# Splitting the DRAM side of the HWDGE transfers into two or four outer rows, across the edge passes of a GNN kernel

A Trainium2 kernel in raw Bass, reviewed for correctness before it was run.

## The reference

~~~python
import numpy as np
import jax
import jax.numpy as jnp
def _softmax(x, axis=-1):
    return jax.nn.softmax(x, axis=axis)
def _gelu(x):
    return jax.nn.gelu(x, approximate=True)
def _silu(x):
    return jax.nn.silu(x)
def _sigmoid(x):
    return jax.nn.sigmoid(x)
def _layernorm(x, axis=-1, eps=1e-05):
    m = jnp.mean(x, axis=axis, keepdims=True)
    v = jnp.var(x, axis=axis, keepdims=True)
    return (x - m) / jnp.sqrt(v + eps)
def _scatter_add(tgt, idx, src, axis=0):
    return tgt.at[idx].add(src)
def _segment_sum(src, seg, n):
    return jax.ops.segment_sum(src, seg, n)
kernel_name = 'mk_gnn_resnorm_d4_gnn_r8_0df0b2'
def setup_inputs(seed: int=0):
    np.random.seed(seed)
    _w = jnp.asarray
    def _rec_inputs():
        import jax
        import jax.numpy as jnp
        _gk = jax.random.key(seed)
        x = -0.0001006 + 1 * jax.random.normal(jax.random.fold_in(_gk, 1), (12500, 48), jnp.float32)
        src = jax.random.randint(jax.random.fold_in(_gk, 2), (400000,), 0, 12500, jnp.int32)
        dst = jax.random.randint(jax.random.fold_in(_gk, 3), (400000,), 0, 12500, jnp.int32)
        _o = jnp.argsort(dst, stable=True)
        src = src[_o]
        dst = dst[_o]
        edge_attr_32 = 0.000189758 + 1.00013 * jax.random.normal(jax.random.fold_in(_gk, 13), (400000, 32), jnp.float32)
        edge_attr_40 = jax.random.uniform(jax.random.fold_in(_gk, 14), (400000, 40), jnp.float32, 0.0, 1)
        edge_weight = jax.random.uniform(jax.random.fold_in(_gk, 16), (400000,), jnp.float32, 0.0, 6.99999)
        node_type_119 = jax.random.randint(jax.random.fold_in(_gk, 17), (12500,), 0, 119, jnp.int32)
        node_vec = jax.random.uniform(jax.random.fold_in(_gk, 18), (12500,), jnp.float32, 0.0, 1.49999)
        return (x, src, dst, edge_attr_32, edge_attr_40, edge_weight, node_type_119, node_vec)
    x, src, dst, edge_attr_32, edge_attr_40, edge_weight, node_type_119, node_vec = _rec_inputs()
    def _L0_gnn_setup():
        import jax, jax.numpy as jnp
        import numpy as np
        N_NODES = 12500
        key = jax.random.key(seed)
        k1, k2, k3, k4, k5, k6 = jax.random.split(key, 6)
        node_dim, edge_dim, hidden = (48, 32, 128)
        E = 200000
        x = jax.random.normal(k1, (N_NODES, node_dim), dtype=jnp.float32)
        edge_index = jax.random.randint(k2, (2, E), 0, N_NODES, dtype=jnp.int64)
        edge_attr = jax.random.normal(k3, (E, edge_dim), dtype=jnp.float32)
        in_dim = 2 * node_dim + edge_dim
        s1 = 1.0 / np.sqrt(in_dim)
        s2 = 1.0 / np.sqrt(hidden)
        W1 = jax.random.uniform(k4, (in_dim, hidden), minval=-s1, maxval=s1, dtype=jnp.float32)
        b1 = jax.random.uniform(k5, (hidden,), minval=-s1, maxval=s1, dtype=jnp.float32)
        W2 = jax.random.uniform(k6, (hidden, node_dim), minval=-s2, maxval=s2, dtype=jnp.float32)
        b2 = jnp.zeros((node_dim,), dtype=jnp.float32)
        return {'x': x, 'edge_index': edge_index, 'edge_attr': edge_attr, 'W1': W1, 'b1': b1, 'W2': W2, 'b2': b2}
    _L0_gnn_all = _L0_gnn_setup()
    _L0_gnn_in = {k: v for k, v in _L0_gnn_all.items() if k in ('W1', 'b1', 'W2', 'b2')}
    del _L0_gnn_all
    def _L1_gnn_setup():
        import jax, jax.numpy as jnp
        import numpy as np
        N_NODES = 6250
        N_EDGES = 200000
        D_IN = 48
        D_OUT = 48
        key = jax.random.key(seed)
        k1, k2, k3, k4 = jax.random.split(key, 4)
        features = jax.random.normal(k1, (N_NODES, D_IN), dtype=jnp.float32)
        src = jax.random.randint(k2, (N_EDGES,), 0, N_NODES, dtype=jnp.int64)
        dst = jax.random.randint(k3, (N_EDGES,), 0, N_NODES, dtype=jnp.int64)
        std = np.sqrt(2.0 / (D_IN + D_OUT))
        W = jax.random.normal(k4, (D_OUT, D_IN), dtype=jnp.float32) * std
        b = jnp.zeros((D_OUT,), dtype=jnp.float32)
        return {'features': features, 'src': src, 'dst': dst, 'W': W, 'b': b}
    _L1_gnn_all = _L1_gnn_setup()
    _L1_gnn_in = {k: v for k, v in _L1_gnn_all.items() if k in ('W', 'b')}
    del _L1_gnn_all
    def _L2_gnn_setup():
        import jax, jax.numpy as jnp
        import numpy as np
        N_NODES = 12500
        N_EDGES = 200000
        IN_F = 48
        OUT_F = 48
        key = jax.random.key(seed)
        k1, k2, k3, k4 = jax.random.split(key, 4)
        x = jax.random.normal(k1, (N_NODES, IN_F), dtype=jnp.float32)
        edge_index = jax.random.randint(k2, (2, N_EDGES), 0, N_NODES, dtype=jnp.int32)
        bound = 1.0 / np.sqrt(IN_F)
        W = jax.random.uniform(k3, (OUT_F, IN_F), minval=-bound, maxval=bound, dtype=jnp.float32)
        b = jax.random.uniform(k4, (OUT_F,), minval=-bound, maxval=bound, dtype=jnp.float32)
        return {'x': x, 'edge_index': edge_index, 'W': W, 'b': b}
    _L2_gnn_all = _L2_gnn_setup()
    _L2_gnn_in = {k: v for k, v in _L2_gnn_all.items() if k in ('W', 'b')}
    del _L2_gnn_all
    def _L3_gnn_setup():
        import jax, jax.numpy as jnp
        import numpy as np
        CUTOFF = 6.0
        LN_EPS = 1e-05
        key = jax.random.key(seed)
        ks = jax.random.split(key, 16)
        N, E, H, R, NEL, G = (6250, 100000, 48, 40, 119, 32)
        inp = {'h': jax.random.normal(ks[0], (N, H), jnp.float32), 'edge_index': jax.random.randint(ks[1], (2, E), 0, N, jnp.int64), 'edge_attr': jax.random.uniform(ks[2], (E, R), jnp.float32), 'distances': jax.random.uniform(ks[3], (E,), jnp.float32) * 7.0, 'atom_z': jax.random.randint(ks[4], (N,), 0, NEL, jnp.int64), 'node_mult': jax.random.uniform(ks[5], (N,), jnp.float32) + 0.5, 'batch': jnp.zeros((N,), jnp.int64), 'W1': jax.random.normal(ks[6], (H, R), jnp.float32) / np.sqrt(R), 'b1': jax.random.normal(ks[7], (H,), jnp.float32) * 0.01, 'W2': jax.random.normal(ks[8], (H, H), jnp.float32) / np.sqrt(H), 'b2': jax.random.normal(ks[9], (H,), jnp.float32) * 0.01, 'emb': jax.random.normal(ks[10], (NEL, G), jnp.float32) * 0.01, 'adaptW': jax.random.normal(ks[11], (G, G), jnp.float32) * 0.01, 'gamma': jnp.ones((H,), jnp.float32), 'beta': jnp.zeros((H,), jnp.float32)}
        return inp
    _L3_gnn_all = _L3_gnn_setup()
    _L3_gnn_in = {k: v for k, v in _L3_gnn_all.items() if k in ('W1', 'b1', 'W2', 'b2', 'emb', 'adaptW', 'gamma', 'beta')}
    del _L3_gnn_all
    return {'x': x, 'src': src, 'dst': dst, 'edge_attr_32': edge_attr_32, 'edge_attr_40': edge_attr_40, 'edge_weight': edge_weight, 'node_type_119': node_type_119, 'node_vec': node_vec, 'L0_gnn_W1': _L0_gnn_in['W1'], 'L0_gnn_b1': _L0_gnn_in['b1'], 'L0_gnn_W2': _L0_gnn_in['W2'], 'L0_gnn_b2': _L0_gnn_in['b2'], 'L1_gnn_W': _L1_gnn_in['W'], 'L1_gnn_b': _L1_gnn_in['b'], 'L2_gnn_W': _L2_gnn_in['W'], 'L2_gnn_b': _L2_gnn_in['b'], 'L3_gnn_W1': _L3_gnn_in['W1'], 'L3_gnn_b1': _L3_gnn_in['b1'], 'L3_gnn_W2': _L3_gnn_in['W2'], 'L3_gnn_b2': _L3_gnn_in['b2'], 'L3_gnn_emb': _L3_gnn_in['emb'], 'L3_gnn_adaptW': _L3_gnn_in['adaptW'], 'L3_gnn_gamma': _L3_gnn_in['gamma'], 'L3_gnn_beta': _L3_gnn_in['beta']}
def reference(x, src, dst, edge_attr_32, edge_attr_40, edge_weight, node_type_119, node_vec, L0_gnn_W1, L0_gnn_b1, L0_gnn_W2, L0_gnn_b2, L1_gnn_W, L1_gnn_b, L2_gnn_W, L2_gnn_b, L3_gnn_W1, L3_gnn_b1, L3_gnn_W2, L3_gnn_b2, L3_gnn_emb, L3_gnn_adaptW, L3_gnn_gamma, L3_gnn_beta):
    import jax
    import jax.numpy as jnp
    def _L0_gnn_ref(x, edge_index, edge_attr, W1, b1, W2, b2):
        import jax, jax.numpy as jnp
        import numpy as np
        N_NODES = 12500
        src, dst = (edge_index[0], edge_index[1])
        x_i = x[dst]
        x_j = x[src]
        tmp = jnp.concatenate([x_i, x_j, edge_attr], axis=1)
        h = jax.nn.relu(tmp @ W1 + b1)
        msg = h @ W2 + b2
        out = jax.ops.segment_sum(msg, dst, num_segments=N_NODES)
        return out
    def _L1_gnn_ref(features, src, dst, W, b):
        import jax, jax.numpy as jnp
        import numpy as np
        N_NODES = 6250
        N_EDGES = 200000
        D_IN = 48
        D_OUT = 48
        n = features.shape[0]
        ones = jnp.ones(src.shape[0], dtype=features.dtype)
        out_deg = jax.ops.segment_sum(ones, src, num_segments=n)
        in_deg = jax.ops.segment_sum(ones, dst, num_segments=n)
        ci = jax.lax.rsqrt(jnp.maximum(out_deg, 1.0))
        cj = jax.lax.rsqrt(jnp.maximum(in_deg, 1.0))
        msg = features[src] * ci[src][:, None]
        agg = jax.ops.segment_sum(msg, dst, num_segments=n) * cj[:, None]
        h = jnp.where(in_deg[:, None] > 0, agg, features)
        out = jax.nn.relu(h @ W.T + b)
        return out
    def _L2_gnn_ref(x, edge_index, W, b):
        import jax, jax.numpy as jnp
        import numpy as np
        N_NODES = 12500
        N_EDGES = 200000
        IN_F = 48
        OUT_F = 48
        row, col = (edge_index[0], edge_index[1])
        n = x.shape[0]
        deg = jnp.bincount(row, length=n).astype(x.dtype)
        deg_inv_sqrt = jnp.where(deg > 0, jax.lax.rsqrt(jnp.where(deg > 0, deg, 1.0)), 0.0)
        norm = deg_inv_sqrt[row] * deg_inv_sqrt[col]
        msg = norm[:, None] * x[col]
        agg = jax.ops.segment_sum(msg, row, num_segments=n)
        out = agg @ W.T + b
        return jax.nn.relu(out)
    def _L3_gnn_ref(h, edge_index, edge_attr, distances, atom_z, node_mult, batch, W1, b1, W2, b2, emb, adaptW, gamma, beta):
        import jax, jax.numpy as jnp
        import numpy as np
        CUTOFF = 6.0
        LN_EPS = 1e-05
        src, dst = (edge_index[0], edge_index[1])
        N = h.shape[0]
        gate = jax.nn.silu(edge_attr @ W1.T + b1) @ W2.T + b2
        ei = emb[atom_z[src]]
        ej = emb[atom_z[dst]]
        adapt_logit = jnp.sum(ei * (ej @ adaptW.T), axis=-1, keepdims=True)
        gate = gate + adapt_logit
        cw = jnp.where(distances < CUTOFF, 0.5 * (jnp.cos(jnp.pi * distances / CUTOFF) + 1.0), 0.0)
        mj = node_mult[dst]
        msg = gate * h[dst] * (cw * mj)[:, None]
        agg = jax.ops.segment_sum(msg, src, num_segments=N)
        tot = jax.ops.segment_sum(mj, src, num_segments=N)
        agg = agg / jnp.clip(tot, 1e-08, None)[:, None]
        x = h + agg
        mu = jnp.mean(x, axis=-1, keepdims=True)
        var = jnp.mean(jnp.square(x - mu), axis=-1, keepdims=True)
        return (x - mu) / jnp.sqrt(var + LN_EPS) * gamma + beta
    edge_index = jnp.stack([src, dst])
    batch0 = jnp.zeros((12500,), jnp.int32)
    x = _layernorm(x + _L0_gnn_ref(x, edge_index, edge_attr_32, L0_gnn_W1, L0_gnn_b1, L0_gnn_W2, L0_gnn_b2), axis=-1)
    x = _layernorm(x + _L1_gnn_ref(x, src, dst, L1_gnn_W, L1_gnn_b), axis=-1)
    x = _layernorm(x + _L2_gnn_ref(x, edge_index, L2_gnn_W, L2_gnn_b), axis=-1)
    x = _layernorm(x + _L3_gnn_ref(x, edge_index, edge_attr_40, edge_weight, node_type_119, node_vec, batch0, L3_gnn_W1, L3_gnn_b1, L3_gnn_W2, L3_gnn_b2, L3_gnn_emb, L3_gnn_adaptW, L3_gnn_gamma, L3_gnn_beta), axis=-1)
    return x
_drawn_inputs = setup_inputs
def setup_inputs(seed=0):
    import zlib
    import numpy as np
    out = dict(_drawn_inputs(seed))
    spreads = {'L0_gnn_b2': (0.0, 0.1),
     'L1_gnn_b': (0.0, 0.1),
     'L3_gnn_gamma': (1.0, 0.2),
     'L3_gnn_beta': (0.0, 0.1)}
    factors = {'edge_attr_40': 5.424,
     'edge_weight': 4.697,
     'node_vec': 7.341,
     'L3_gnn_b1': 64.0,
     'L3_gnn_b2': 64.0,
     'L3_gnn_emb': 64.0,
     'L3_gnn_adaptW': 64.0}
    for name, (base, spread) in spreads.items():
        noise = np.random.default_rng([zlib.crc32(name.encode()), seed]).standard_normal(out[name].shape)
        drawn = base * np.exp(spread * noise) if base else spread * noise
        out[name] = jnp.asarray(drawn.astype(out[name].dtype))
    for name, factor in factors.items():
        out[name] = (out[name] * factor).astype(out[name].dtype)
    return out
~~~

## The kernel before

This version passed the check below.

Parts that the change does not touch are left out, as marked.

~~~python
import concourse.bass as bass
from concourse import mybir
from concourse.alu_op_type import AluOpType as ALU
from contextlib import ExitStack
import math
F32, BF16, F16, I32, I16 = mybir.dt.float32, mybir.dt.bfloat16, mybir.dt.float16, mybir.dt.int32, mybir.dt.int16
ACT = mybir.ActivationFunctionType
AX = mybir.AxisListType.X
ds = bass.ds
P = 128
CT = 5
NCH = 5
GT = CT * NCH
WN = 32
SPLIT = 3
WK = SPLIT * WN
WD = 6
SC = 3
ST = SC * CT
DT = GT - ST
GE = GT * P
CE = CT * P
F = 48
H0 = 128
EA, EB = 32, 40
NTYPE, G = 119, 32
BW = H0 + G
YW = F + G
F2 = 2 * F
LOW = 4096.0
BUILT = 5
MW = F + 1
CUTOFF = 6.0
LN_EPS = 1e-5
BANK = 512
AHEAD = 3
ROUND_BIT = 512
GROUPS = (40, 28, 20, 15, 12, 10)
PARTS = len(GROUPS)
OW = MW + 1
RB = (10, 10, 10, 10)
LINE = 16
RT = sum(RB)
RUN = 10
# ... lines 45 to 65 left out
        assert P * self.TT < 1 << 24 and max(self.steps) <= P
        self.HB = self.NB // 2
        assert self.NB % 2 == 0 and self.HB * WD <= BANK and DT * WD <= P
        self.ND = -(-self.NP // WD)
        self.CB = max(k for k in range(1, 8) if self.NB % k == 0)
        self.NC = self.NB // self.CB
def links(eng, sem, base=0):
    count = [0]
    def link(ins):
        count[0] += 1
        ins.then_inc(sem, 1)
        eng.wait_ge(sem, base + count[0])
    return link
def bc(ap, shape):
    return ap.to_broadcast(shape)
def gnn(nc, a, out):
    pl = Plan(*a["size"])
    N, E, NT, NG, NB, NP = pl.N, pl.E, pl.NT, pl.NG, pl.NB, pl.NP
    def dram(name, shape, dt=F32):
        return nc.dram_tensor(name, shape, dt, kind="Internal").ap()
    d = dict(
        ids16=dram("ids16", [1, E], I16),
        meta=dram("meta", [NG, NCH + 1], I32),
        meta1=dram("meta1", [NG, DT + 1], I32),
        atab=dram("atab", [NP, H0]),
        btab=dram("btab", [NP, BW]),
        esrc=dram("esrc", [P, NT, G]),
        degs=dram("degs", [NB, P]),
        y1=dram("y1", [NP, F]),
        ptab=dram("ptab", [NP, G]),
        y2=dram("y2", [NP, SPLIT, YW], BF16),
# ... lines 97 to 103 left out
    with ctx:
        def sb(name, shape, dt=F32):
            return ctx.enter_context(nc.sbuf_tensor(name, shape, dt))
# ... lines 107 to 124 left out
        ps = ctx.enter_context(nc.psum_tensor("ps", [P, 8 * BANK], F32))
        with nc.sbuf_tensor("degrow", [1, NP], F32) as degrow:
# ... lines 127 to 131 left out
        with ExitStack() as dense:
            def tile(name, shape, dt):
                return dense.enter_context(nc.sbuf_tensor(name, shape, dt))
# ... lines 135 to 145 left out
class Stage:
# ... lines 147 to 155 left out
    def sb(self, name, shape, dt=F32):
        return self.ctx.enter_context(self.nc.sbuf_tensor(f"{self.name}_{name}", shape, dt))
    def sem(self, name):
        self.sems.append(self.nc.alloc_semaphore(f"{self.name}_{name}"))
# ... lines 160 to 162 left out
def prologue(nc, pl, a, d, r, ps):
    NT, NG, E, NB = pl.NT, pl.NG, pl.E, pl.NB
    M = NCH + 1
    CB, NC = pl.CB, pl.NC
    CN = CB * P
    KX = 65
    HALVES = [(0, (CB + 1) // 2), ((CB + 1) // 2, CB)]
    bank = ps[:, :].rearrange("p (b c) -> p b c", c=BANK)
    with Stage(nc, "pro") as s:
# ... lines 172 to 321 left out
        def _(act):
# ... lines 323 to 336 left out
            for c in range(NC):
# ... lines 338 to 343 left out
                for h, (first, end) in enumerate(HALVES):
                    act.wait_ge(mm, c * 2 + h + 1)
                    copy(sta[:, k, first:end, :], bank[:, first:end, 0:H0], ACT.Copy)
                    copy(stb[:, k, first:end, :], bank[:, first:end, H0:H0 + BW], ACT.Copy)
                    copy(stp[:, k, first:end, :], bank[:, first:end, 2 * H0 + G:2 * H0 + 2 * G], ACT.Copy).then_inc(taken, 1)
                act.wait_ge(taken, c * 2 + 2)
                act.dma_start(d["btab"][rows, :].rearrange("(b p) h -> p b h", p=P), stb[:, k, :, :]).then_inc(b_out[k], 16)
                act.dma_start(d["atab"][rows, :].rearrange("(b p) h -> p b h", p=P), sta[:, k, :, :]).then_inc(a_out[k], 16)
                act.dma_start(d["ptab"][rows, :].rearrange("(b p) h -> p b h", p=P), stp[:, k, :, :]).then_inc(p_out[k], 16)
                if c + 2 < NC:
                    load(c + 2)
# ... lines 355 to 358 left out
def load_group(eng, who, pl, r, g):
# ... lines 360 to 371 left out
    return v[0:NCH], v[NCH], v[NCH + 1], v[NCH + 2]
def window_at(nc, pl, start, k):
    return nc.s_assert_within(start + k * WN, 0, pl.NP - WN,
                              skip_runtime_bounds_check_because="windows start WN * rounds before the end at the latest")
def chunk_cols(c):
    return slice(c * CT, (c + 1) * CT)
def chunk_edges(c):
    return slice(c * CE, (c + 1) * CE)
def pass0(nc, pl, a, d, r, ps):
    NG, NB, NT = pl.NG, pl.NB, pl.NT
# ... lines 382 to 386 left out
    KW = WN + EA
    SET = NCH * H0
    with Stage(nc, "l0") as s:
# ... lines 390 to 423 left out
        acc_ready = s.sem("acc_ready")
        acc_added = s.sem("acc_added")
        hs_ready = s.sem("hs_ready")
        hs_sum = s.sem("hs_sum")
        hist_free, hist_copied, hist_out, self_hist = (s.sem(k) for k in ("hist_free", "hist_copied", "hist_out", "self_hist"))
        sd_used = s.sem("sd_used")
        win_used = s.sem("win_used")
        self_nid, self_rel, self_sd = (s.sem(k) for k in ("self_nid", "self_rel", "self_sd"))
        block = s.block()
        @block.sync
        def _(sp):
            with sp.Fori(0, NG) as g:
                starts, rounds, before, _last = load_group(sp, "sp", pl, r, g)
                sp.wait_ge(sd_used, g + 1)
                sp.nop(nofuse=True)
                sp.dma_start(dstb[:, ds((g % 2) * GE, GE)], d["ids16"][0:1, ds(g * GE, GE)].to_broadcast([WN, GE])).then_inc(dstb_in, 16)
                for c in range(NCH):
                    t0 = g * GT + c * CT
                    sp.wait_ge(hid_ready, g * NCH + c + 1)
                    sp.nop(nofuse=True)
                    sp.dma_start(sd[:, chunk_cols(c), :], a["sd"][:, ds(t0, CT), :]).then_inc(sd_in[c], 16)
                sp.wait_ge(dstb_in, (g + 1) * 16)
                sp.wait_ge(wz, 1)
                sp.nop(nofuse=True)
                with sp.Fori(0, rounds) as k:
                    w = before + k
                    sp.wait_ge(win_used, w + 1)
                    sp.nop(nofuse=True)
                    for c in range(NCH):
                        sp.dma_start(rhs[0:WN, ds(rhs_set(w, k) * SET + c * H0, H0)],
                                     d["atab"][ds(window_at(nc, pl, starts[c], k), WN), :]).then_inc(win_in, 16)
                    sp.wait_ge(win_in, (w + 1) * 16 * NCH)
                    sp.nop(nofuse=True)
            sp.wait_ge(sd_used, NG + 1)
            sp.dma_start(dstb[:, (NG % 2) * GE:(NG % 2 + 1) * GE], d["ids16"][0:1, (NG - 1) * GE:NG * GE].to_broadcast([WN, GE])).then_inc(dstb_in, 16)
            sp.wait_ge(dstb_in, (NG + 1) * 16)
            with sp.Fori(NG - 1, NG) as g:
                _starts, _rounds, _before, last = load_group(sp, "sp", pl, r, g)
                sp.wait_ge(acc_added, last * (2 * NCH) + (2 * NCH + 1))
                sp.nop(nofuse=True)
            sp.dma_start(d["degs"].rearrange("(o b) p -> o (b p)", o=1), degrow[:, :]).then_inc(deg_out, 16)
            sp.wait_ge(deg_out, 16)
        @block.gpsimd
        def _(pool):
            with pool.Fori(0, NG) as g:
                for c in range(NCH):
                    pool.wait_ge(sd_in[c], (g + 1) * 16)
                    pool.wait_ge(hid_ready, g * NCH + c + 1)
                    pool.wait_ge(est[c], (g + 1) * 16)
                    pool.nop(nofuse=True)
                    for t in range(c * CT, (c + 1) * CT):
                        pool.indirect_dma_start(rows[:, t, :], None, d["btab"], bass.IndirectOffsetOnAxis(
                            ap=sd[:, t, 0:1], axis=0)).then_inc(gat[c], 16)
        @block.vector
        def _(dve):
# ... lines 479 to 490 left out
            def one_hot(g, c):
                v.tensor_tensor(lhs[0:WN, chunk_edges(c)], bc(nid[:, c:c + 1], [WN, CE]), dstb[:, ds((g % 2) * GE + c * CE, CE)], ALU.is_equal).then_inc(oht_ready, 1)
            def first_nodes(g):
                base = r["basef"][0:WN, ds(g, 1), :]
                v.tensor_scalar(nid[:, :], base.rearrange("p o c -> p (o c)"), r["iota_p"][0:WN, :], None, ALU.add).then_inc(self_nid, 1)
            first_nodes(0)
            dve.wait_ge(self_nid, 1)
            dve.wait_ge(dstb_in, 16)
            for c in range(AHEAD):
                one_hot(0, c)
            for part in range(PARTS):
              with dve.Fori(pl.begin[part], pl.begin[part] + GROUPS[part]) as g:
                starts, rounds, before, last = load_group(dve, "dve", pl, r, g)
                base = r["basef"][:, ds(g, 1), :]
                for c in range(NCH):
                    dve.wait_ge(sd_in[c], (g + 1) * 16)
                v.tensor_copy(dcolf[:, :], sd[:, :, 1]).then_inc(self_sd, 1)
                v.tensor_scalar(slo[:, :], sd[:, :, 0], 127, None, ALU.bitwise_and).then_inc(self_sd, 1)
                v.tensor_scalar(shi[:, :], sd[:, :, 0], 7, None, ALU.arith_shift_right).then_inc(self_sd, 1)
                dve.wait_ge(self_sd, g * 5 + 3)
                dve.sem_inc(sd_used, 1)
# ... lines 512 to 516 left out
                def source_digits(c):
                    v.tensor_tensor(hlo[:, c, :, :], bc(count_row[:, None, :], [P, CT, P]),
                                    bc(slof[:, chunk_cols(c)].rearrange("p (t o) -> p t o", o=1), [P, CT, P]), ALU.is_equal)
                    v.tensor_tensor(hhi[:, c, :, :], bc(count_row[:, None, 0:NB], [P, CT, NB]),
                                    bc(shif[:, chunk_cols(c)].rearrange("p (t o) -> p t o", o=1), [P, CT, NB]), ALU.is_equal).then_inc(hs_ready, 1)
                def by_edge(steps, i):
                    dve.wait_ge(self_rel, steps)
# ... lines 524 to 528 left out
                with dve.Fori(0, rounds) as k:
# ... lines 530 to 533 left out
                    for c in range(NCH):
# ... lines 535 to 538 left out
                        v.tensor_tensor(rows[:, chunk_cols(c), 0:H0], rows[:, chunk_cols(c), 0:H0],
                                        pre[c % 2].rearrange("p (t h) -> p t h", h=H0), ALU.add).then_inc(pre_added, 1)
                        if c == NCH // 2:
                            by_edge(before + g + 2, w + before)
                    dve.wait_ge(oht_ready, made + NCH)
                    v.tensor_scalar(nid[:, :], nid[:, :], float(WN), None, ALU.add).then_inc(self_nid, 1)
                    dve.wait_ge(self_nid, w + g + 2)
# ... lines 546 to 552 left out
                dve.wait_ge(self_nid, last + g + 3)
                dve.wait_ge(dstb_in, (g + 2) * 16)
                for c in range(AHEAD):
                    one_hot(g + 1, c)
# ... lines 557 to 576 left out
        def _(pe):
# ... lines 578 to 582 left out
            for part in range(PARTS):
              with pe.Fori(pl.begin[part], pl.begin[part] + GROUPS[part]) as g:
                _starts, rounds, before, last_round = load_group(pe, "pe", pl, r, g)
                with pe.Fori(0, rounds) as k:
                    w = before + k
                    n = w * NCH
                    pe.wait_ge(win_in, (w + 1) * 16 * NCH)
                    pe.wait_ge(eat_in, (g + 1) * 16)
                    for c in range(NCH):
                        pe.wait_ge(oht_ready, n + g * AHEAD + (c + 1))
# ... lines 593 to 620 left out
                                        start=False, stop=False, skip_group_check=True)
                last.then_inc(hs_sum, 1)
        @block.scalar
        def _(act):
            act.sem_inc(hid_ready, 5)
            for c in range(NCH):
                act.sem_inc(est[c], 16)
            act.wait_ge(wz, 1)
            for k in range(2 * NCH):
                act.dma_start(rhs[WN:KW, k * H0:(k + 1) * H0], a["W1_0"][2 * F:2 * F + EA, :]).then_inc(w_in, 16)
            for part in range(PARTS):
              with act.Fori(pl.begin[part], pl.begin[part] + GROUPS[part]) as g:
                _starts, rounds, before, last = load_group(act, "act", pl, r, g)
                act.wait_ge(hid_ready, g * NCH + NCH)
                act.nop(nofuse=True)
                act.dma_start(lhs[WN:KW, :], a["ea32T"][:, ds(g * GE, GE)]).then_inc(eat_in, 16)
                for c in range(NCH):
                    act.wait_ge(pre_added, last * NCH + c + 3)
                    act.wait_ge(hid_free, before * NCH + c + 1)
                    nc.scalar.activation(hid[:, chunk_cols(c), :], rows[:, chunk_cols(c), 0:H0], ACT.Relu).then_inc(hid_ready, 1)
                    act.dma_start(d["esrc"][:, ds(g * GT + c * CT, CT), :], rows[:, chunk_cols(c), H0:BW]).then_inc(est[c], 16)
              act.wait_ge(hist_copied, part + 1)
              act.nop(nofuse=True)
              act.dma_start(d["hist"][:, part, :], hist[:, :]).then_inc(hist_out, 16)
            act.wait_ge(hist_out, (PARTS + 1) * 16)
            for c in range(NCH):
                act.wait_ge(est[c], (NG + 1) * 16)
def rhs_set(w, k):
    return w % 2 + ((k + (ROUND_BIT - 1)) // ROUND_BIT) * 2
def runs_of(pl):
    return [(b, min(RUN, pl.NB - b)) for b in range(0, pl.NB, RUN)]
def per_block(column, count):
    return bc(column.rearrange("p (b o) -> p b o", o=1), [P, count, F])
def epilogue0(nc, pl, a, d, r, ps):
    NB = pl.NB
    runs = runs_of(pl)
    n = len(runs)
    x, acc = r["x"], r["acc"]
    with Stage(nc, "e0") as s:
# ... lines 660 to 688 left out
        def _(sp):
            sp.dma_start(degt[:, :], d["degs"]).then_inc(deg_in, 16)
            sp.dma_start(w2[:, :], a["W2_0"]).then_inc(w_in, 16)
            sp.dma_start(b2[:, :], a["b2_0"].rearrange("(o h) -> o h", o=1).to_broadcast([P, F])).then_inc(w_in, 16)
            sp.dma_start(r["meta1"][:, :, 0:DT + 1], d["meta1"].rearrange("(o g) w -> o g w", o=1)).then_inc(meta_in, 16)
            sp.dma_start(bas[:, :, :], d["meta1"].rearrange("(o g) w -> o g w", o=1).to_broadcast([P, pl.NG, DT + 1])).then_inc(meta_in, 16)
            for c, (b, k) in enumerate(runs):
                sp.wait_ge(y_ready, c + 1)
# ... lines 697 to 831 left out
def pass1(nc, pl, a, d, r, ps):
    NG, NB, TT, HB = pl.NG, pl.NB, pl.TT, pl.HB
    MOST = max(pl.steps)
    ADDS = SC + DT
# ... lines 836 to 843 left out
    PB = BANK // NB
    totals = [ps[:, (4 + q // PB) * BANK + q % PB * NB:(4 + q // PB) * BANK + (q % PB + 1) * NB] for q in range(PARTS)]
    acc = r["acc"]
    LB = 4
    batches = [(b, min(LB, NB - b)) for b in range(0, NB, LB)]
    with Stage(nc, "l1") as s:
# ... lines 850 to 891 left out
        gat = [s.sem(f"gat{c}") for c in range(SC)]
        zs, z_out = s.sem("zs"), s.sem("z_out")
        row_free, ohe_ready, acc_ready, acc_added = (s.sem(k) for k in ("row_free", "ohe_ready", "acc_ready", "acc_added"))
        ones_set, totals_ready, first_set, count_set = (s.sem(k) for k in ("ones_set", "totals_ready", "first_set", "count_set"))
        hot_ready, cum_ready, cum_read, rank_done = (s.sem(k) for k in ("hot_ready", "cum_ready", "cum_read", "rank_done"))
        okey_ready, built, taken, packed_ready = (s.sem(k) for k in ("okey_ready", "built", "taken", "packed_ready"))
        blk_ready, blk_out = s.sem("blk_ready"), s.sem("blk_out")
        self_id, self_key, self_shift, self_rank, self_prep, self_blk = (s.sem(k) for k in (
            "self_id", "self_key", "self_shift", "self_rank", "self_prep", "self_blk"))
        block = s.block()
        @block.sync
        def _(sp):
            with sp.Fori(0, NG) as g:
                sp.wait_ge(ids_used, g + 1)
                sp.nop(nofuse=True)
                sp.dma_start(ids[:, ds(g % 2, 1), :, :].rearrange("p o t k -> p (o t) k"), a["sd"][:, ds(g * GT, GT), :]).then_inc(ids_in, 16)
                sp.wait_ge(ids_in, (g + 1) * 16)
                sp.nop(nofuse=True)
                sp.wait_ge(group_done, g + 1)
                sp.nop(nofuse=True)
                sp.dma_start(sd[:, ds(g % 2, 1), :, :].rearrange("p o t k -> p (o t) k"), a["sd"][:, ds(g * GT, ST), :]).then_inc(sd_in, 16)
                sp.wait_ge(sd_in, (g + 1) * 16)
                sp.nop(nofuse=True)
            sp.wait_ge(blk_ready, RT + 1)
            for q, (step0, steps) in enumerate(zip(pl.step0, pl.steps)):
                sp.dma_start(d["blocks"][step0:step0 + steps, :], blk[0:steps, q, :]).then_inc(blk_out, 16)
            sp.wait_ge(blk_out, PARTS * 16)
        @block.scalar
        def _(act):
            order = d["order"].rearrange("(p t) f -> p (t f)", t=TT)
            KZ = pl.ZT * OW
            act.dma_start(hist[:, :, :], d["hist"]).then_inc(hist_in, 16)
            act.sem_inc(taken, 2)
            act.wait_ge(zs, 1)
            for q, (b, k) in enumerate(batches):
                act.wait_ge(lone_turned, q + 1)
                nc.scalar.activation(acc[0:F, b * P:(b + k) * P], turned[q % 2][:, 0:k * P], ACT.Copy).then_inc(lone_set, 1)
            with act.Fori(0, NG) as g:
                bodies, before, _last = load_bodies(act, "act", pl, r, g)
                act.dma_start(order[:, ds(g * KZ, KZ)], zero[:, :]).then_inc(z_out, 16)
                with act.Fori(0, bodies) as k:
                    w = before + k
                    for t in range(DT):
                        act.wait_ge(built, w * DT + t + 1 + BUILT)
                        if t == 0:
                            act.wait_ge(packed_ready, w + 1)
                        nc.scalar.activation(adj[:, :, t * WD:(t + 1) * WD].rearrange("p (h n) d -> p h n d", n=HB),
                                             pair[t % 2].rearrange("p h (n d) -> p h n d", d=WD), ACT.Copy).then_inc(taken, 1)
            act.wait_ge(z_out, NG * 16)
        @block.gpsimd
        def _(pool):
            def gather(g, slot, behind):
                pool.wait_ge(sd_in, (g + 1) * 16)
                pool.nop(nofuse=True)
                for c in range(SC):
# ... lines 947 to 949 left out
                    for t in range(c * CT, (c + 1) * CT):
                        pool.indirect_dma_start(rows[:, slot, t, :], None, d["y1"], bass.IndirectOffsetOnAxis(
                            ap=sd[:, slot, t, 0:1], axis=0)).then_inc(gat[c], 16)
            assert NG % 2 == 1
            with pool.Fori(0, 1) as g:
# ... lines 955 to 959 left out
        def _(dve):
# ... lines 961 to 964 left out
            v.memset(ones[:, :], 1.0).then_inc(ones_set, 1)
            v.memset(zero[:, :], 0.0).then_inc(zs, 1)
            v.tensor_scalar(has_none[:, :], r["indeg"][:, :], 0.0, None, ALU.is_le).then_inc(none_set, 1)
            v.tensor_scalar(earlier[:, :], r["iota_row"][:, :], r["iota_p"][:, :], None, ALU.is_gt)
# ... lines 969 to 997 left out
            for q in range(PARTS):
                v.tensor_scalar(last_tile[0:1, q, :], first_tile[0:1, q, :], float(P), float(pl.step0[q] * RT * P), ALU.mult, ALU.add).then_inc(first_set, 1)
            dve.wait_ge(count_set, 1)
            dve.sem_inc(acc_added, 1)
# ... lines 1002 to 1020 left out
            def group(g, part):
                mine = ids[:, ds(g % 2, 1), :, :].rearrange("p o t k -> p (o t) k")
                dve.wait_ge(ids_in, (g + 1) * 16)
                dve.nop(nofuse=True)
                v.tensor_copy(nodes[:, :], mine[:, :, 1]).then_inc(self_id, 1)
# ... lines 1026 to 1035 left out
                v.tensor_copy(r["lof"][:, ds(g * GT, GT)], digits[:, 0, :]).then_inc(self_id, 1)
                v.tensor_copy(far[:, ST:ST + GT], digits[:, 1, :]).then_inc(self_id, 1)
                v.tensor_copy(lo_d[:, :], digits[:, 0, ST:GT]).then_inc(self_id, 1)
                v.tensor_scalar(hi6[:, :], digits[:, 1, ST:GT], float(WD), 1.0, ALU.mult, ALU.add).then_inc(self_id, 1)
                v.scalar_tensor_tensor(near[:, :], nodes[:, ST:GT], 16.0, r["dbase"][:, ds(g, 1), :].rearrange("p o t -> p (o t)"), ALU.mult, ALU.subtract).then_inc(self_id, 1)
# ... lines 1041 to 1218 left out
def epilogue1(nc, pl, a, d, r, ps):
    NB = pl.NB
# ... lines 1221 to 1371 left out
def pass3(nc, pl, a, d, r, ps):
    scatter_pass(nc, pl, a, d, r, ps, 3)
def load_places(eng, who, pl, r, blk, n, first, count):
    if who not in r["regs"]:
        r["regs"][who] = [eng.alloc_register(f"{who}{i}") for i in range(max(RB))]
# ... lines 1377 to 1379 left out
def scatter_pass(nc, pl, a, d, r, ps, layer):
    NG, NB, NT, TT = pl.NG, pl.NB, pl.NT, pl.TT
    READ0 = GROUPS[0]
    gated = layer == 3
    EV = (CT + 1) // 2
    HE = EV * P
    pairs, singles, job0 = (GATES3 if gated else GATES2)
    JOBS = pairs + singles
    assert JOBS < READ0 and 2 * GATES2[0] + GATES2[1] == GATES3[2] and job0 + 2 * pairs + singles == (NG if gated else GATES3[2])
    EDGE = 32 if gated else 16
# ... lines 1390 to 1392 left out
    def item0(g, many):
        return g * (2 * NCH) if many == 2 else (g + pairs) * NCH
    def job(g, many, j):
        return job0 + many * g + j if many == 2 else job0 + pairs + g
    table = d["htab"] if gated else d["y2"]
    LW = MW if gated else YW
    SET = NCH * LW
# ... lines 1400 to 1403 left out
    WIDE = NB * MW
    agg = r["agg"]
    order = d["order"].rearrange("(p t) f -> p t f", t=TT)
    LAST = len(RB) - 1
    with Stage(nc, f"l{layer}") as s:
# ... lines 1409 to 1462 left out
            dist = s.sb("dist", [P, 2, GT])
            under = s.sb("under", [P, 2, GT])
            cut = s.sb("cut", [P, 2, GT])
            self_cut, cut_made, self_coef, self_gate = s.sem("self_cut"), s.sem("cut_made"), s.sem("self_coef"), s.sem("self_gate")
        block = s.block()
        @block.sync
        def _(sp):
            def load_order(n):
                sp.wait_ge(agg_added, n * RT + 2)
                sp.wait_ge(blk_in, (n + 1) * 16)
                sp.nop(nofuse=True)
                sp.dma_start(blk[:, ds(n % 2, 1), :, 0:RB[0]].rearrange("o q b k -> o (q b) k"), d["blocks"][ds(n, 1), :].rearrange("o (b k) -> o b k", k=RB[0])).then_inc(blk_in, 16)
                for b in range(len(RB)):
                    sp.wait_ge(red_ready, n * len(RB) + b + 1)
                    sp.nop(nofuse=True)
                    sp.dma_start(ordb[b][:, :, :], order[:, ds(n * RT + first[b], RB[b]), :]).then_inc(ord_in[b], 16)
            def load_edges(g):
                starts, rounds, before, _last = load_group(sp, "sp", pl, r, g)
                sp.wait_ge(group_done, g + 1)
                sp.nop(nofuse=True)
                sp.dma_start(dstb[:, ds((g % 2) * GE, GE)], d["ids16"][0:1, ds(g * GE, GE)].to_broadcast([WK, GE])).then_inc(ids_in, 16)
                with sp.Fori(0, rounds) as k:
                    w = before + k
                    sp.wait_ge(win_used, w + 1)
                    sp.nop(nofuse=True)
                    for c in range(NCH):
                        sp.dma_start(win[:, ds((w % 2) * SET + c * LW, LW)], table[ds(window_at(nc, pl, starts[c], k), WN), :, :].rearrange("n q f -> q n f")).then_inc(win_in, 16)
                    sp.wait_ge(win_in, (w + 1) * 16 * NCH)
                    sp.nop(nofuse=True)
                if gated:
                    sp.dma_start(dist[:, ds(g % 2, 1), :].rearrange("p o t -> p (o t)"), a["dist"][:, ds(g * GT, GT)]).then_inc(edge_in, 16)
                    sp.dma_start(gin[:, ds(g % 2, 1), :, :].rearrange("p o t f -> p (o t f)"), d["gates"][:, ds(g * GT, GT), :].rearrange("p t f -> p (t f)")).then_inc(edge_in, 16)
                else:
                    sp.dma_start(esr[:, ds(g % 2, 1), :, :].rearrange("p o t f -> p (o t f)"), d["esrc"][:, ds(g * GT, GT), :].rearrange("p t f -> p (t f)")).then_inc(edge_in, 16)
                sp.wait_ge(ids_in, (g + 1) * 16)
                sp.nop(nofuse=True)
                sp.wait_ge(edge_in, (g + 1) * EDGE)
                sp.nop(nofuse=True)
            def load_features(g, many):
                for j in range(many):
                    for c in range(NCH):
                        sp.wait_ge(z_ready, item0(g, many) + (j * NCH + c + 1 if many == 2 else NCH + c + 1))
                        sp.nop(nofuse=True)
                        sp.dma_start(eat[:, j, c, :], a["ea40P"][:, ds(job(g, many, j) * (NCH * HE) + c * HE, HE)]).then_inc(ea_in[j][c], 16)
            for begin, end, many in spans:
                with sp.Fori(begin, end) as g:
                    load_edges(g)
                    load_features(g, many)
            with sp.Fori(JOBS, READ0) as g:
                load_edges(g)
            for h in range(2):
                sp.wait_ge(made_out[h], stores(h) * 16 + 16)
            for part in range(1, PARTS):
                begin = pl.begin[part]
                with sp.Fori(begin, begin + 1) as g:
                    load_edges(g)
                    for c in range(NCH):
                        sp.wait_ge(sc[c], begin * CT * 16)
                    load_order(g - READ0)
# ... lines 1522 to 1550 left out
        def _(dve):
# ... lines 1552 to 1570 left out
            def block_digits(n, b):
                lo = ordb[b][:, :, MW:OW]
                dve.wait_ge(ord_in[b], (n + 1) * 16)
                v.tensor_tensor(ohs[b][:, :, :], bc(count_row[:, None, :], [P, RB[b], P]), bc(lo, [P, RB[b], P]), ALU.is_equal).then_inc(ohs_ready, 1)
            def block_sums(n, b):
                if b == 0:
                    dve.wait_ge(blk_in, (n + 2) * 16)
                    dve.wait_ge(agg_zero, 4)
                places = load_places(dve, "place", pl, r, blk, n, first[b], RB[b])
                dve.wait_ge(red_ready, n * len(RB) + b + 1 + len(RB))
                for k in range(RB[b]):
                    nth = first[b] + k
                    dve.wait_ge(agg_added, n * RT + nth + (RT + 1 if nth else RT + 2))
                    cols = agg[:, ds(places[k] + (nth % 2) * WIDE, MW)]
                    v.tensor_tensor(cols, cols, red[b % 2][:, k * MW:(k + 1) * MW], ALU.add).then_inc(agg_added, 1)
            def group(g, reading, late, head):
                n = g - READ0
                _starts, rounds, before, last = load_group(dve, "dve", pl, r, g)
                dve.wait_ge(self_nid, before + g + 1)
                v.tensor_scalar(nid[:, :], r["basef"][0:WK, ds(g, 1), :].rearrange("p o c -> p (o c)"), in_win[:, :], None, ALU.add).then_inc(self_nid, 1)
                if gated:
                    mine = ds(g * GT, GT)
# ... lines 1593 to 1598 left out
                with dve.Fori(0, rounds) as k:
                    w = before + k
                    m = w * NCH
                    dve.wait_ge(self_nid, w + g + 2)
                    dve.wait_ge(ids_in, (g + 1) * 16)
                    for c in range(NCH):
                        dve.wait_ge(look_ready, m + c + 1)
                        v.tensor_tensor(oht[:, chunk_edges(c)], bc(nid[:, c:c + 1], [WK, CE]), dstb[:, ds((g % 2) * GE + c * CE, CE)], ALU.is_equal).then_inc(oht_ready, 1)
                    dve.wait_ge(oht_ready, m + NCH)
                    v.tensor_scalar(nid[:, :], nid[:, :], float(WN), None, ALU.add).then_inc(self_nid, 1)
                if gated and not reading:
                    dve.wait_ge(edge_in, (g + 1) * EDGE)
                    dve.wait_ge(coef_ready, g + 1)
                    v.tensor_tensor(gate[:, :, 0:F], gin[:, ds(g % 2, 1), :, :].rearrange("p o t f -> p (o t) f"),
# ... lines 1613 to 1666 left out
        def _(pe):
# ... lines 1668 to 1673 left out
            def block_reduce(n, b):
                pe.wait_ge(ohs_ready, n * len(RB) + b + 1)
                pe.wait_ge(ord_in[b], (n + 1) * 16)
                pe.wait_ge(agg_added, n * RT + RT + 2 + (first[b - 1] if b >= 2 else first[LAST] - RT if b == 0 else 0))
                for k in range(RB[b]):
                    done = t.matmul(red[b % 2][:, k * MW:(k + 1) * MW], ohs[b][:, k, :],
                                    ordb[b][:, k, 0:MW], start=True, stop=True)
                done.then_inc(red_ready, 1)
            def make_hidden(g, many, i):
                pe.wait_ge(ea_in[i // NCH][i % NCH], (g + 1) * 16)
                pe.wait_ge(sil_ready, item0(g, many) + i + 1)
                t.matmul(zps, w1[:, :], eat[:, i // NCH, i % NCH, :], start=True, stop=True).then_inc(z_ready, 1)
            def make_gates(g, many, i):
                pe.wait_ge(sil_ready, item0(g, many) + i + 2)
# ... lines 1688 to 1698 left out
            def look_up(g):
                _starts, rounds, before, last_round = load_group(pe, "pe", pl, r, g)
                with pe.Fori(0, rounds) as k:
                    w = before + k
                    n = w * NCH
                    pe.wait_ge(win_in, (w + 1) * 16 * NCH)
                    for c in range(NCH):
                        pe.wait_ge(oht_ready, n + c + 1)
# ... lines 1707 to 1730 left out
        def _(act):
# ... lines 1732 to 1743 left out
            def cut_weights(g):
                slot = ds(g % 2, 1)
                act.wait_ge(edge_in, (g + 1) * EDGE)
                act.nop(nofuse=True)
                nc.scalar.activation(under[:, slot, :], dist[:, slot, :], ACT.Relu, bias=six[:, :], scale=-1.0).then_inc(self_cut, 1)
                act.wait_ge(self_cut, g * 2 + 1)
                act.nop(nofuse=True)
                nc.scalar.activation(cut[:, slot, :], under[:, slot, :], ACT.Sin, bias=minus_half_pi[:, :], scale=math.pi / CUTOFF).then_inc(self_cut, 1)
                act.wait_ge(self_cut, g * 2 + 2)
                act.nop(nofuse=True)
                nc.scalar.activation(cut[:, slot, :], cut[:, slot, :], ACT.Identity, bias=half[:, :], scale=0.5).then_inc(cut_made, 1)
            def silu(g, many, i):
                act.wait_ge(z_ready, item0(g, many) + i + 1 + 2 * NCH)
                nc.scalar.activation(sil[0:2 * F, i % 2, :], zps, ACT.Silu, bias=b1[:, :]).then_inc(sil_ready, 1)
            def copy_made(g, many, i):
                j, c, h = i // NCH, i % NCH, i % 2
                act.wait_ge(made_ready, item0(g, many) + i + 1)
                act.nop(nofuse=True)
                act.wait_ge(made_out[h], (g * NCH + i // 2 if many == 2 else pairs * NCH + (g - pairs) * ((NCH + 1 - h) // 2) + i // 2) * 16 + 16)
                nc.scalar.activation(made[:, h, :], gps, ACT.Copy).then_inc(made_copied, 1)
                act.wait_ge(made_copied, item0(g, many) + i + 2)
                act.nop(nofuse=True)
                act.dma_start(d["gates"][:, ds(job(g, many, j) * GT + c * CT, CT), :].rearrange("p t f -> p (t f)"), made[:, h, :]).then_inc(made_out[h], 16)
            def some_jobs(g, many, c):
                if many and c == 0:
                    silu(g, many, 0)
                for i in range(c * many, (c + 1) * many):
                    if i + 1 < many * NCH:
                        silu(g, many, i + 1)
                    copy_made(g, many, i)
            if gated:
                cut_weights(0)
            def group(g, head, reading, end, many):
                _starts, _rounds, _before, last = load_group(act, "act", pl, r, g)
                def make_gates(c):
                    for t in range(c * CT, (c + 1) * CT):
                        done = nc.scalar.activation(gate[:, t, 0:F], gin[:, ds(g % 2, 1), t, :].rearrange("p o f -> p (o f)"), ACT.Identity,
                                                    bias=cwa[:, t:t + 1], scale=cwg[:, t:t + 1])
                    done.then_inc(gate_ready, 1)
                def begin(c):
# ... lines 1784 to 1789 left out
                    nc.scalar.activation(msg[:, chunk_cols(c), MW:OW], r["lof"][:, cols].rearrange("p (t o) -> p t o", o=1), ACT.Copy)
                    nc.scalar.activation(uring[:, chunk_cols(c)], r["uidx"][:, cols], ACT.Copy).then_inc(u_ready, 1)
                def clear_look(c):
                    act.wait_ge(look_taken, g * NCH + c + 1)
                    nc.scalar.activation(look[c], bc(zero[:, :].rearrange("p (t f) -> p t f", f=1), [P, CT, LW]), ACT.Copy).then_inc(look_zero, 1)
                if gated and reading:
                    act.wait_ge(edge_in, (g + 1) * EDGE)
                    act.wait_ge(coef_ready, g + 1)
                    for c in range(NCH):
# ... lines 1799 to 1810 left out
            for k in range(4):
                nc.scalar.activation(agg[:, k * (WIDE // 2):(k + 1) * (WIDE // 2)], bc(zero[:, 0:1], [P, WIDE // 2]), ACT.Copy).then_inc(agg_zero, 1)
            for begin, end, many in spans:
                with act.Fori(begin + 1, end + 1) as g:
# ... lines 1815 to 1820 left out
            for h in range(2):
                act.wait_ge(made_out[h], stores(h) * 16 + 16)
def epilogue2(nc, pl, a, d, r, ps):
    NB = pl.NB
# ... lines 1825 to 1828 left out
    with Stage(nc, "e2") as s:
# ... lines 1830 to 1853 left out
        def _(sp):
            sp.dma_start(b1[:, :], a["b_2"].rearrange("(o h) -> o h", o=1).to_broadcast([P, F])).then_inc(w_in, 16)
            sp.wait_ge(w_set, 1)
            for k in range(2):
# ... lines 1858 to 1974 left out
def epilogue3(nc, pl, a, d, r, ps, out):
    NB, N = pl.NB, pl.N
# ... lines 1977 to 2136 left out
def kernel(**inputs):
# ... lines 2138 to 2160 left out
    a = {k: nc.dram_tensor(f"in_{k}", v.shape, mybir.dt.from_np(v.dtype), kind="ExternalInput").ap()
         for k, v in arrays.items()}
    a["size"] = (n, e)
    out = nc.dram_tensor("out_0", (n, F), F32, kind="ExternalOutput").ap()
# ... lines 2165 to 2168 left out
~~~

## The change

A DMA spreads over as many engines as divide the slowest dimension of both of its access patterns. The new helper `queues` views the DRAM side of a transfer as `(a p) f -> a p f` with `a` equal to `FEW` (2) or `SOME` (4). The SBUF side keeps its partition dimension, and the element order is unchanged. The small `sd`, `dist` and pass 0 window loads use `FEW`; wider rows such as edge features, gates and ordered blocks use `SOME`.

~~~diff
--- before.py
+++ after.py
@@ -77,8 +77,13 @@
         eng.wait_ge(sem, base + count[0])
     return link
 def bc(ap, shape):
     return ap.to_broadcast(shape)
+FEW, SOME = 2, 4
+def queues(ap, k):
+    if len(ap.shape) == 2:
+        return ap.rearrange("(a p) f -> a p f", a=k)
+    return ap.rearrange("(a p) t f -> a p t f", a=k)
 def gnn(nc, a, out):
     pl = Plan(*a["size"])
     N, E, NT, NG, NB, NP = pl.N, pl.E, pl.NT, pl.NG, pl.NB, pl.NP
     def dram(name, shape, dt=F32):
@@ -435,14 +440,14 @@
             with sp.Fori(0, NG) as g:
                 starts, rounds, before, _last = load_group(sp, "sp", pl, r, g)
                 sp.wait_ge(sd_used, g + 1)
                 sp.nop(nofuse=True)
-                sp.dma_start(dstb[:, ds((g % 2) * GE, GE)], d["ids16"][0:1, ds(g * GE, GE)].to_broadcast([WN, GE])).then_inc(dstb_in, 16)
+                sp.dma_start(dstb[:, ds((g % 2) * GE, GE)], queues(d["ids16"][0:1, ds(g * GE, GE)].to_broadcast([WN, GE]), SOME)).then_inc(dstb_in, 16)
                 for c in range(NCH):
                     t0 = g * GT + c * CT
                     sp.wait_ge(hid_ready, g * NCH + c + 1)
                     sp.nop(nofuse=True)
-                    sp.dma_start(sd[:, chunk_cols(c), :], a["sd"][:, ds(t0, CT), :]).then_inc(sd_in[c], 16)
+                    sp.dma_start(sd[:, chunk_cols(c), :].rearrange("p t k -> p (t k)"), queues(a["sd"][:, ds(t0, CT), :].rearrange("p t k -> p (t k)"), FEW)).then_inc(sd_in[c], 16)
                 sp.wait_ge(dstb_in, (g + 1) * 16)
                 sp.wait_ge(wz, 1)
                 sp.nop(nofuse=True)
                 with sp.Fori(0, rounds) as k:
@@ -450,9 +455,9 @@
                     sp.wait_ge(win_used, w + 1)
                     sp.nop(nofuse=True)
                     for c in range(NCH):
                         sp.dma_start(rhs[0:WN, ds(rhs_set(w, k) * SET + c * H0, H0)],
-                                     d["atab"][ds(window_at(nc, pl, starts[c], k), WN), :]).then_inc(win_in, 16)
+                                     queues(d["atab"][ds(window_at(nc, pl, starts[c], k), WN), :], FEW)).then_inc(win_in, 16)
                     sp.wait_ge(win_in, (w + 1) * 16 * NCH)
                     sp.nop(nofuse=True)
             sp.wait_ge(sd_used, NG + 1)
             sp.dma_start(dstb[:, (NG % 2) * GE:(NG % 2 + 1) * GE], d["ids16"][0:1, (NG - 1) * GE:NG * GE].to_broadcast([WN, GE])).then_inc(dstb_in, 16)
@@ -632,14 +637,14 @@
               with act.Fori(pl.begin[part], pl.begin[part] + GROUPS[part]) as g:
                 _starts, rounds, before, last = load_group(act, "act", pl, r, g)
                 act.wait_ge(hid_ready, g * NCH + NCH)
                 act.nop(nofuse=True)
-                act.dma_start(lhs[WN:KW, :], a["ea32T"][:, ds(g * GE, GE)]).then_inc(eat_in, 16)
+                act.dma_start(lhs[WN:KW, :], queues(a["ea32T"][:, ds(g * GE, GE)], SOME)).then_inc(eat_in, 16)
                 for c in range(NCH):
                     act.wait_ge(pre_added, last * NCH + c + 3)
                     act.wait_ge(hid_free, before * NCH + c + 1)
                     nc.scalar.activation(hid[:, chunk_cols(c), :], rows[:, chunk_cols(c), 0:H0], ACT.Relu).then_inc(hid_ready, 1)
-                    act.dma_start(d["esrc"][:, ds(g * GT + c * CT, CT), :], rows[:, chunk_cols(c), H0:BW]).then_inc(est[c], 16)
+                    act.dma_start(queues(d["esrc"][:, ds(g * GT + c * CT, CT), :], SOME), rows[:, chunk_cols(c), H0:BW]).then_inc(est[c], 16)
               act.wait_ge(hist_copied, part + 1)
               act.nop(nofuse=True)
               act.dma_start(d["hist"][:, part, :], hist[:, :]).then_inc(hist_out, 16)
             act.wait_ge(hist_out, (PARTS + 1) * 16)
@@ -903,14 +908,14 @@
         def _(sp):
             with sp.Fori(0, NG) as g:
                 sp.wait_ge(ids_used, g + 1)
                 sp.nop(nofuse=True)
-                sp.dma_start(ids[:, ds(g % 2, 1), :, :].rearrange("p o t k -> p (o t) k"), a["sd"][:, ds(g * GT, GT), :]).then_inc(ids_in, 16)
+                sp.dma_start(ids[:, ds(g % 2, 1), :, :].rearrange("p o t k -> p (o t k)"), queues(a["sd"][:, ds(g * GT, GT), :].rearrange("p t k -> p (t k)"), FEW)).then_inc(ids_in, 16)
                 sp.wait_ge(ids_in, (g + 1) * 16)
                 sp.nop(nofuse=True)
                 sp.wait_ge(group_done, g + 1)
                 sp.nop(nofuse=True)
-                sp.dma_start(sd[:, ds(g % 2, 1), :, :].rearrange("p o t k -> p (o t) k"), a["sd"][:, ds(g * GT, ST), :]).then_inc(sd_in, 16)
+                sp.dma_start(sd[:, ds(g % 2, 1), :, :].rearrange("p o t k -> p (o t k)"), queues(a["sd"][:, ds(g * GT, ST), :].rearrange("p t k -> p (t k)"), FEW)).then_inc(sd_in, 16)
                 sp.wait_ge(sd_in, (g + 1) * 16)
                 sp.nop(nofuse=True)
             sp.wait_ge(blk_ready, RT + 1)
             for q, (step0, steps) in enumerate(zip(pl.step0, pl.steps)):
@@ -927,9 +932,9 @@
                 act.wait_ge(lone_turned, q + 1)
                 nc.scalar.activation(acc[0:F, b * P:(b + k) * P], turned[q % 2][:, 0:k * P], ACT.Copy).then_inc(lone_set, 1)
             with act.Fori(0, NG) as g:
                 bodies, before, _last = load_bodies(act, "act", pl, r, g)
-                act.dma_start(order[:, ds(g * KZ, KZ)], zero[:, :]).then_inc(z_out, 16)
+                act.dma_start(queues(order[:, ds(g * KZ, KZ)], SOME), zero[:, :]).then_inc(z_out, 16)
                 with act.Fori(0, bodies) as k:
                     w = before + k
                     for t in range(DT):
                         act.wait_ge(built, w * DT + t + 1 + BUILT)
@@ -1474,14 +1479,14 @@
                 sp.dma_start(blk[:, ds(n % 2, 1), :, 0:RB[0]].rearrange("o q b k -> o (q b) k"), d["blocks"][ds(n, 1), :].rearrange("o (b k) -> o b k", k=RB[0])).then_inc(blk_in, 16)
                 for b in range(len(RB)):
                     sp.wait_ge(red_ready, n * len(RB) + b + 1)
                     sp.nop(nofuse=True)
-                    sp.dma_start(ordb[b][:, :, :], order[:, ds(n * RT + first[b], RB[b]), :]).then_inc(ord_in[b], 16)
+                    sp.dma_start(ordb[b][:, :, :].rearrange("p t f -> p (t f)"), queues(order[:, ds(n * RT + first[b], RB[b]), :].rearrange("p t f -> p (t f)"), SOME)).then_inc(ord_in[b], 16)
             def load_edges(g):
                 starts, rounds, before, _last = load_group(sp, "sp", pl, r, g)
                 sp.wait_ge(group_done, g + 1)
                 sp.nop(nofuse=True)
-                sp.dma_start(dstb[:, ds((g % 2) * GE, GE)], d["ids16"][0:1, ds(g * GE, GE)].to_broadcast([WK, GE])).then_inc(ids_in, 16)
+                sp.dma_start(dstb[:, ds((g % 2) * GE, GE)], queues(d["ids16"][0:1, ds(g * GE, GE)].to_broadcast([WK, GE]), SOME)).then_inc(ids_in, 16)
                 with sp.Fori(0, rounds) as k:
                     w = before + k
                     sp.wait_ge(win_used, w + 1)
                     sp.nop(nofuse=True)
@@ -1489,12 +1494,12 @@
                         sp.dma_start(win[:, ds((w % 2) * SET + c * LW, LW)], table[ds(window_at(nc, pl, starts[c], k), WN), :, :].rearrange("n q f -> q n f")).then_inc(win_in, 16)
                     sp.wait_ge(win_in, (w + 1) * 16 * NCH)
                     sp.nop(nofuse=True)
                 if gated:
-                    sp.dma_start(dist[:, ds(g % 2, 1), :].rearrange("p o t -> p (o t)"), a["dist"][:, ds(g * GT, GT)]).then_inc(edge_in, 16)
-                    sp.dma_start(gin[:, ds(g % 2, 1), :, :].rearrange("p o t f -> p (o t f)"), d["gates"][:, ds(g * GT, GT), :].rearrange("p t f -> p (t f)")).then_inc(edge_in, 16)
+                    sp.dma_start(dist[:, ds(g % 2, 1), :].rearrange("p o t -> p (o t)"), queues(a["dist"][:, ds(g * GT, GT)], FEW)).then_inc(edge_in, 16)
+                    sp.dma_start(gin[:, ds(g % 2, 1), :, :].rearrange("p o t f -> p (o t f)"), queues(d["gates"][:, ds(g * GT, GT), :].rearrange("p t f -> p (t f)"), SOME)).then_inc(edge_in, 16)
                 else:
-                    sp.dma_start(esr[:, ds(g % 2, 1), :, :].rearrange("p o t f -> p (o t f)"), d["esrc"][:, ds(g * GT, GT), :].rearrange("p t f -> p (t f)")).then_inc(edge_in, 16)
+                    sp.dma_start(esr[:, ds(g % 2, 1), :, :].rearrange("p o t f -> p (o t f)"), queues(d["esrc"][:, ds(g * GT, GT), :].rearrange("p t f -> p (t f)"), SOME)).then_inc(edge_in, 16)
                 sp.wait_ge(ids_in, (g + 1) * 16)
                 sp.nop(nofuse=True)
                 sp.wait_ge(edge_in, (g + 1) * EDGE)
                 sp.nop(nofuse=True)
@@ -1502,9 +1507,9 @@
                 for j in range(many):
                     for c in range(NCH):
                         sp.wait_ge(z_ready, item0(g, many) + (j * NCH + c + 1 if many == 2 else NCH + c + 1))
                         sp.nop(nofuse=True)
-                        sp.dma_start(eat[:, j, c, :], a["ea40P"][:, ds(job(g, many, j) * (NCH * HE) + c * HE, HE)]).then_inc(ea_in[j][c], 16)
+                        sp.dma_start(eat[:, j, c, :], queues(a["ea40P"][:, ds(job(g, many, j) * (NCH * HE) + c * HE, HE)], SOME)).then_inc(ea_in[j][c], 16)
             for begin, end, many in spans:
                 with sp.Fori(begin, end) as g:
                     load_edges(g)
                     load_features(g, many)
@@ -1762,9 +1767,9 @@
                 act.wait_ge(made_out[h], (g * NCH + i // 2 if many == 2 else pairs * NCH + (g - pairs) * ((NCH + 1 - h) // 2) + i // 2) * 16 + 16)
                 nc.scalar.activation(made[:, h, :], gps, ACT.Copy).then_inc(made_copied, 1)
                 act.wait_ge(made_copied, item0(g, many) + i + 2)
                 act.nop(nofuse=True)
-                act.dma_start(d["gates"][:, ds(job(g, many, j) * GT + c * CT, CT), :].rearrange("p t f -> p (t f)"), made[:, h, :]).then_inc(made_out[h], 16)
+                act.dma_start(queues(d["gates"][:, ds(job(g, many, j) * GT + c * CT, CT), :].rearrange("p t f -> p (t f)"), SOME), made[:, h, :]).then_inc(made_out[h], 16)
             def some_jobs(g, many, c):
                 if many and c == 0:
                     silu(g, many, 0)
                 for i in range(c * many, (c + 1) * many):
~~~

## The check

The check is the build for the chip, then a run in the instruction-level simulator with its race detector on. The run must end, and the outputs must be finite and agree with the reference within bounds. The ways it can end:

A. it passes
B. a data race: two accesses to the same memory (SBUF, PSUM or DRAM) that nothing orders, a PSUM bank conflict among them
C. a semaphore race: a wait that different increments can meet, or an increment or clear that is not ordered with a wait and can change what the wait sees
D. deadlock or hang: instructions wait on each other for ever, whether the build finds the cycle, the simulator stops, or the run times out
E. NaN or inf turns up in an output or on the way
F. wrong values: finite, but they differ from the reference by more than the check allows
G. a read of memory that was never written or still holds another tile's data, or an access out of bounds
H. the build refuses the kernel: no space, an operand or instruction that the hardware rules do not allow, or a check of the builder such as low-precision accumulation
I. the chip stops the program with an error

## The review, before the run

The change touches only access patterns. No wait, increment, buffer size or loop bound differs. What can break is the shape algebra, the builder's acceptance of unequal shapes, and any ordering that depended on how a DMA finishes.

**Element order.** `(a p) f -> a p f` only splits the outer dimension, so the walk order is the same as before. The other side still walks p, then f. Safe.

**Divisibility.**
- 128 rows split by 2 or 4: `sd`, `ids`, `dist`, `gates`, `esrc`, `order`.
- 32 rows: `ids16` broadcast to `WN`, 8 per part; `ea32T`, 8 per part; the `atab` window, 16 per part.
- 96 rows: `ids16` broadcast to `WK`, 24 per part.
- `ea40P` packs two tiles of `EB = 40` for `sil[0:2 * F]`, so probably 80 rows, 20 per part. Its shape is not shown, but any packing of two 40-row blocks at aligned starts divides by 4.

**Broadcast sources.** The dimension of step 0 splits into two dimensions of step 0. A source may repeat, so this is legal.

**Merged dimensions.**
- `sd[:, chunk_cols(c), :]` becomes 10 contiguous elements per row on both sides.
- `ids` becomes 1·25·2 = 50 on both sides; the `sd` load of pass 1 becomes 15·2 = 30.
- `ordb[b]` becomes 10·50 = 500, and `order` has exactly `OW` columns, because pass 1 views it as `(t f)` with `KZ = pl.ZT * OW`. The merges are contiguous because every inner dimension is taken whole.

**Unequal shapes.** There is a precedent in code that already passed. The window load writes `win[:, ds(...)]`, 96 rows, from `table[...].rearrange("n q f -> q n f")`, which is [3, 32, LW]. A two-dimensional SBUF side against a three-dimensional DRAM side therefore builds and computes correctly. The new stores to `order` and `gates` are the same thing in the other direction.

**Semaphores.** The Trainium skill's DMA page says an HWDGE copy on k engines gets 16 − k of its increments at once, so only a full count is meaningful.
- `win_in` is waited at `(w + 1) * 16 * NCH`, all five loads.
- `edge_in` is waited at `(g + 1) * EDGE`, with EDGE 32 for the two gated loads.
- `dstb_in`, `ids_in` and pass 1's `sd_in` are waited by the issuing engine before the next trip.
- Pass 0's `sd_in[c]` is followed by `sd_used`, which gates the next group's loads.
- `made_out[h]` covers every earlier store of that half before `made[:, h, :]` is rewritten.
- `est[c]` is waited by Pool before it gathers over `rows` again.
- `z_out` is waited only as the total `NG * 16`.

No wait relies on a partial count, so the early increments of a smaller k open neither a data race nor a semaphore race.

**Descriptors.** The worst of the changed transfers is `esrc`: 640 runs of 32 elements in all, far below 65,535 even on one engine.

**Numerics and initialisation.** The same bytes reach the same addresses, so nothing new is unwritten or stale.

**Least trusted place.** `queues(d["esrc"][:, ds(g * GT + c * CT, CT), :], SOME)` is the only use of the four-dimensional branch. The destination is [4, 32, 5, 32] and the source is `rows[:, chunk_cols(c), H0:BW]`, [128, 5, 32] with a tile step of `BW`. The source cannot be merged to two dimensions. If the builder brings both sides to a common shape and allows only three dimensions, it refuses this line. No four-dimensional DMA is visible elsewhere as a precedent.

Against that, the DMA page describes the engine count as taken from each pattern's own slowest dimension, which implies that the two sides may be carried with different shapes. The DRAM side is also fully regular: 5·32 is contiguous, and the step of `a` is 32 rows, so a normaliser can reduce it. The four-dimensional branch was also written for this one site, with matching inner runs of 32. Refusal is a real risk but the less likely outcome.

Chances: A 0.66, B 0.03, C 0.03, D 0.02, E 0.01, F 0.03, G 0.01, H 0.20, I 0.01.

Forecast: A

## The result

The version passed the check. It also gave the right result on a Trainium2 chip.

## Which parts matter

Each of these was run through the same check:

- the change without its part at lines 636 to 907 (from `act.dma_start(lhs[WN:KW, :], a["ea32T"][:, ds(g * GE, GE)]).then_inc(e`) of the kernel before: passed the check
- the change without its part at lines 912 to 931 (from `sp.dma_start(sd[:, ds(g % 2, 1), :, :].rearrange("p o t k -> p (o t) k`) of the kernel before: passed the check
- the change without its part at lines 1493 to 1766 (from `sp.dma_start(dist[:, ds(g % 2, 1), :].rearrange("p o t -> p (o t)"), a`) of the kernel before: passed the check

## Why

The change passes because it alters how a transfer is cut up, and neither which bytes go where nor when anyone waits. The passing run covers every changed line together. The three runs with a part left out also passed, so they separate nothing. They show only that none of those parts props up the rest.

**Byte order.** `"(a p) f -> a p f"` puts the new dimension outside, so the DRAM side is walked in the same row order as before. `"(p a) f -> a p f"` would build shapes of the same size but pair SBUF partition 1 with DRAM row `k`, most likely giving finite wrong values (not run).

**The split is on the DRAM side at every site.** The Trainium skill's DMA page says the partition of an SBUF-side pattern comes from dim 0 alone, and later steps run inside that partition's row. With `queues` on `made[:, h, :]` instead of `d["gates"]`, dim 0 would have four entries instead of the 128 partitions (not run).

**Unequal shapes.** The unchanged load of `win` from `table[...].rearrange("n q f -> q n f")` already paired two dimensions with three. The new case was the `esrc` store, [4, 32, 5, 32] from `rows[:, chunk_cols(c), H0:BW]`. The passing run settles that the builder takes it. Merging `(t k)` or `(t f)` keeps the other sites simpler; whether they would build unmerged is not run.

**Partial counts.** By the same page, an HWDGE copy on k engines posts 16 − k increments at once. If k were 2, each window load of pass 0 would post 14, so its five loads would post 70 of 80 before any data need land. What keeps this right is that `win_in` is waited at `(w + 1) * 16 * NCH`. In the same way, `dist` at k = 2 and `gin` at k = 4 would post 14 + 12 = 26 early. A wait of `g * EDGE + 16` for `dist` alone could then be met too soon, but `cut_weights` waits `(g + 1) * EDGE`, the total of both.

**Reuse of buffers.**
- `rows` and `est[c]`: the Activation engine adds 16 first, so Pool's wait for `(g + 1) * 16` in group g means that the store of group g − 1 has landed. Without it the next gather could overwrite `rows` while the store still reads it.
- `sd` in pass 0: `hid_ready` starts at 5, so `sp.wait_ge(hid_ready, g * NCH + c + 1)` means the Relu of chunk c of group g − 1 is done. That Relu waits on `pre_added`, which follows the add into that chunk's gathered rows (the wait for the gather itself is not among the printed lines). `sd_used` adds that Vector has copied its columns out.
- `lhs[WN:KW, :]`: `act.wait_ge(hid_ready, g * NCH + NCH)` is all five Relus of group g − 1, behind the matmuls that read the old features.
- `made[:, h, :]`: the `made_out[h]` wait counts every earlier store of that half, so each half has at most one store in flight.
- `z_out` may have several stores in flight, but the visible wait is for the total, `NG * 16`.

The evidence does not settle how many engines each transfer really took, nor whether the change makes the kernel faster; no timing is shown. Waits in the omitted lines are covered by the passing runs, not by reading.

## On a chip

This version gave the right result on a Trainium2 chip, so correctness is confirmed there for that run. What stays open is speed and the number of engines used: the DMA page of the skill says a small outermost dimension confines a transfer to at most that many engines and advises against it for using all 16, and nothing shown measures either.

## The review in hindsight

The forecast was right. Two steps decided it: the observation that the `win` load already pairs a two-dimensional SBUF side with a three-dimensional DRAM side, and the check that every visible wait takes a full count, so the early 16 − k increments do no harm. The main doubt, the four-dimensional `esrc` store, was fairly named and weighed; the run closes it. The argument that "a normaliser can reduce it" was a guess that nothing above confirms as the reason.

One reader is not covered by the line "Pass 0's `sd_in[c]` is followed by `sd_used`, which gates the next group's loads." The line is right about the count, since Vector waits for every `sd_in[c]` in full before it increments `sd_used`. For the reuse of `sd` it is not enough: `sd_used` is incremented by Vector after its own copies and says nothing of Pool, which also reads `sd[:, t, 0:1]` as gather offsets. The line that covers Pool is `sp.wait_ge(hid_ready, g * NCH + c + 1)` just before the load. The review's conclusion stands; it did not cite this wait.

## What to carry to other kernels

When a change alters how many engines a DMA uses, look for any wait that counts part of what is in flight on a shared semaphore: on HWDGE a copy on k engines posts 16 − k increments at once, so only the full total means the data has landed. Split dimensions on the DRAM side and leave dim 0 of the SBUF side as the partitions. Check that the split keeps row order, and list every reader of a reloaded buffer with the wait that covers that reader.
